# Aggregation split into two column halves, with the residual add and layer-norm statistics taken per half

A Trainium2 kernel in raw Bass, reviewed for correctness before it was run.

## The reference

~~~python
import numpy as np
import jax
import jax.numpy as jnp
def _softmax(x, axis=-1):
    return jax.nn.softmax(x, axis=axis)
def _gelu(x):
    return jax.nn.gelu(x, approximate=True)
def _silu(x):
    return jax.nn.silu(x)
def _sigmoid(x):
    return jax.nn.sigmoid(x)
def _layernorm(x, axis=-1, eps=1e-5):
    m = jnp.mean(x, axis=axis, keepdims=True)
    v = jnp.var(x, axis=axis, keepdims=True)
    return (x - m) / jnp.sqrt(v + eps)
def _scatter_add(tgt, idx, src, axis=0):
    return tgt.at[idx].add(src)
def _segment_sum(src, seg, n):
    return jax.ops.segment_sum(src, seg, n)
kernel_name = 'mk_adj_resnorm_d1_adj_512_8852c8'
def setup_inputs(seed: int = 0):
    np.random.seed(seed)
    _w = jnp.asarray
    def _rec_inputs():
        import jax
        import jax.numpy as jnp
        _gk = jax.random.key(seed)
        x = -0.000929 + 1 * jax.random.normal(jax.random.fold_in(_gk, 1), (8, 2048, 512), jnp.float32)
        _a = jax.random.bernoulli(jax.random.fold_in(_gk, 2), 0.0078125, (2048, 2048))
        adj = _a.astype(jnp.int32)
        return x, adj
    x, adj = _rec_inputs()
    def _L0_gnn_setup():
        import jax, jax.numpy as jnp
        import numpy as np
        B, K, DIN, DOUT = (32, 64, 512, 512)
        key = jax.random.key(seed)
        k1, k2, k3, k4 = jax.random.split(key, 4)
        x = jax.random.normal(k1, (B, K, DIN), dtype=jnp.float32)
        adj = jax.random.randint(k2, (K, K), 0, 2, dtype=jnp.int32)
        W = jax.random.normal(k3, (DOUT, 2 * DIN), dtype=jnp.float32) * 0.02
        b = jax.random.normal(k4, (DOUT,), dtype=jnp.float32) * 0.02
        return {'x': x, 'adj': adj, 'W': W, 'b': b}
    _L0_gnn_all = _L0_gnn_setup()
    _L0_gnn_in = {k: v for k, v in _L0_gnn_all.items() if k in ('W', 'b', )}
    del _L0_gnn_all
    return {
        "x": x,
        "adj": adj,
        "L0_gnn_W": _L0_gnn_in["W"],
        "L0_gnn_b": _L0_gnn_in["b"],
    }
def reference(x, adj, L0_gnn_W, L0_gnn_b):
    import jax
    import jax.numpy as jnp
    def _L0_gnn_ref(x, adj, W, b):
        import jax, jax.numpy as jnp
        import numpy as np
        B, K, DIN, DOUT = (32, 64, 512, 512)
        Din = x.shape[-1]
        Wi, Wj = (W[:, :Din], W[:, Din:])
        mi = jnp.einsum('bkd,od->bko', x, Wi)
        mj = jnp.einsum('bkd,od->bko', x, Wj)
        a = adj.astype(x.dtype)
        deg = a.sum(axis=1)
        out = deg[None, :, None] * (mi + b) + jnp.einsum('ij,bjo->bio', a, mj)
        return out
    x = _layernorm(x + _L0_gnn_ref(x, adj, L0_gnn_W, L0_gnn_b), axis=-1)
    return x
_drawn_inputs = setup_inputs
def setup_inputs(seed=0):
    import zlib
    import numpy as np
    out = dict(_drawn_inputs(seed))
    spreads = {}
    factors = {}
    for name, (base, spread) in spreads.items():
        noise = np.random.default_rng([zlib.crc32(name.encode()), seed]).standard_normal(out[name].shape)
        drawn = base * np.exp(spread * noise) if base else spread * noise
        out[name] = jnp.asarray(drawn.astype(out[name].dtype))
    for name, factor in factors.items():
        out[name] = (out[name] * factor).astype(out[name].dtype)
    return out
~~~

## The kernel before

This version passed the check below.

~~~python
import concourse.bass as bass
from concourse import mybir
from contextlib import ExitStack
def bass_adj_resnorm(nc, x, xt, adjt, wt, b, out):
    fp32 = mybir.dt.float32
    fp32r = mybir.dt.float32r
    bf16 = mybir.dt.bfloat16
    i32 = mybir.dt.int32
    u32 = mybir.dt.uint32
    i8 = mybir.dt.int8
    ALU = mybir.AluOpType
    ACT = mybir.ActivationFunctionType
    AX = mybir.AxisListType
    NB, N, D = x.shape
    DO = wt.shape[2]
    P = 128
    NT = N // P
    DK = D // P
    IB = N // DO
    TPB = DO // P
    GT = 4
    AB = 4
    NG = NT // GT
    NP = NT // 2
    TILES = NB * NT
    WARM_UP = 48
    LN = 7
    EPS = 1e-5
    HI_BITS = 0xFFFFF000
    S = 4096.0
    x_tiles = x.rearrange("b (t p) d -> (b t) p d", p=P)
    out_tiles = out.rearrange("b (t p) d -> (b t) p d", p=P)
    ctx = ExitStack()
    with ctx:
        def sb(name, shape, dt):
            return ctx.enter_context(nc.sbuf_tensor(name, shape, dt))
        def pb(name):
            return ctx.enter_context(nc.psum_tensor(name, [P, 512], fp32))
        def sem(name):
            return ctx.enter_context(nc.semaphore(name))
        mi_dram = nc.dram_tensor("mi_dram", [TILES, P, DO], fp32, kind="Internal").ap()
        adjT8 = sb("adjT8", [P, NT, N], i8)
        adjT = [sb(f"adjT{s}", [P, NT, P], fp32r) for s in range(2)]
        mj_hi = sb("mj_hi", [P, NT, DO], fp32r)
        mj_lo = sb("mj_lo", [P, NT, DO], fp32r)
        W_hi = sb("W_hi", [P, 2 * DK, DO], fp32r)
        W_lo = sb("W_lo", [P, 2 * DK, DO], fp32r)
        W_df = sb("W_df", [P, 2 * DK, DO], fp32r)
        x_raw = [sb(f"x_raw{s}", [P, D], fp32) for s in range(2)]
        x_top = sb("x_top", [P, D], fp32)
        x_hi = [sb(f"x_hi{s}", [P, D], fp32r) for s in range(2)]
        x_lo = [sb(f"x_lo{s}", [P, D], fp32r) for s in range(2)]
        x_df = [sb(f"x_df{s}", [P, D], fp32r) for s in range(2)]
        cross = [sb(f"cross{h}", [P, DO], fp32) for h in range(2)]
        mj = sb("mj", [P, DO], fp32)
        mi = sb("mi", [P, DO], fp32)
        mi_in = [sb(f"mi_in{s}", [P, DO], fp32) for s in range(2)]
        r = [sb(f"r{s}", [P, D], fp32) for s in range(GT)]
        adj_in = [sb(f"adj_in{s}", [P, DO], i32) for s in range(AB)]
        deg_part = sb("deg_part", [P, DO], fp32)
        bias = sb("bias", [P, DO], fp32)
        deg = sb("deg", [P, NT], fp32)
        ones = sb("ones", [P, 2], fp32)
        warm = sb("warm", [P, P], bf16)
        stats = sb("stats", [P, 6], fp32)
        mean_var = sb("mean_var", [P, 2], fp32)
        var_eps = sb("var_eps", [P, 1], fp32)
        std = sb("std", [P, 1], fp32)
        inv0 = sb("inv0", [P, 1], fp32)
        newton = sb("newton", [P, 2], fp32)
        inv_std = sb("inv_std", [P, 1], fp32)
        main_ps = [pb(f"main_ps{h}") for h in range(2)]
        cross_ps = [pb(f"cross_ps{h}") for h in range(2)]
        agg_ps = [pb(f"agg_ps{s}") for s in range(2)]
        deg_ps = pb("deg_ps")
        w_stage = [r[0], r[1], r[2], r[3], mi_in[0], mi_in[1], deg_part, mi]
        w_top = [mj, cross[1]]
        w_loaded = [sem(f"w_loaded{c}") for c in range(2 * DK)]
        w_top_ready = sem("w_top_ready")
        w_hi_ready = sem("w_hi_ready")
        w_lo_ready = sem("w_lo_ready")
        w_ready = sem("w_ready")
        b_loaded = sem("b_loaded")
        x_loaded = [sem(f"x_loaded{s}") for s in range(2)]
        x_top_ready = sem("x_top_ready")
        x_rest_ready = sem("x_rest_ready")
        x_parts_ready = sem("x_parts_ready")
        x_df_ready = sem("x_df_ready")
        cross_done = sem("cross_done")
        cross_ready = sem("cross_ready")
        main_done = sem("main_done")
        mj_ready = sem("mj_ready")
        mj_hi_ready = sem("mj_hi_ready")
        mj_lo_ready = sem("mj_lo_ready")
        mi_ready = sem("mi_ready")
        mi_stored = sem("mi_stored")
        mi_loaded = [sem(f"mi_loaded{s}") for s in range(2)]
        r_loaded = [sem(f"r_loaded{s}") for s in range(GT)]
        adj_loaded = [sem(f"adj_loaded{s}") for s in range(AB)]
        adj_cast = sem("adj_cast")
        deg_part_ready = sem("deg_part_ready")
        deg_in_psum = sem("deg_in_psum")
        deg_ready = sem("deg_ready")
        adjT_ready = sem("adjT_ready")
        zeroed = sem("zeroed")
        mib_ready = sem("mib_ready")
        res_ready = sem("res_ready")
        agg_done = sem("agg_done")
        sum_ready = sem("sum_ready")
        ln_step = sem("ln_step")
        std_ready = sem("std_ready")
        norm_ready = sem("norm_ready")
        out_stored = [sem(f"out_stored{s}") for s in range(GT)]
        block = ctx.enter_context(nc.Block())
        CHUNKS = IB * NT
        PROJ_CHUNKS = 2
        AGG_CHUNKS = [0, 3, 3, 3, 3, 2, 2, 4, 4, 4, 4, 0, 0, 0, 0, 0]
        def agg_chunks(i):
            first = PROJ_CHUNKS * NT + sum(AGG_CHUNKS[:i])
            return range(first, first + AGG_CHUNKS[i])
        def over_batches(eng, batch):
            batch(0)
            with eng.Fori(1, NB - 1) as bt:
                batch(bt)
            batch(NB - 1)
        def over_groups(eng, zero, final, group):
            if zero:
                for g in range(NG):
                    group(g)
            elif final:
                with eng.Fori(0, NG - 1) as g:
                    group(g)
                group(NG - 1)
            else:
                with eng.Fori(0, NG) as g:
                    group(g)
        def known(*v):
            return all(isinstance(a, int) for a in v)
        @block.sync
        def _(sp):
            def load_chunk(c):
                if c >= AB:
                    sp.wait_ge(adj_cast, c - AB + 1)
                    sp.wait_ge(deg_part_ready, c - AB + 1)
                sp.dma_start(adj_in[c % AB][:, :], adjt[c // NT, c % NT]).then_inc(adj_loaded[c % AB], 16)
            sp.dma_start(x_raw[0][:, :], xt[0]).then_inc(x_loaded[0], 16)
            for c in range(DK, 2 * DK):
                sp.dma_start(w_stage[c][:, :], wt[c]).then_inc(w_loaded[c], 16)
            sp.dma_start(x_raw[1][:, :], xt[1]).then_inc(x_loaded[1], 16)
            for c in range(DK):
                sp.dma_start(w_stage[c][:, :], wt[c]).then_inc(w_loaded[c], 16)
            sp.dma_start(bias[:, :], b.partition_broadcast(P)).then_inc(b_loaded, 16)
            for c in range(AB):
                load_chunk(c)
            def load_mi(m, u):
                sp.dma_start(mi_in[u % 2][:, :], mi_dram[m]).then_inc(mi_loaded[u % 2], 16)
            def load_r(m, u):
                sp.dma_start(r[u][:, :], x_tiles[m]).then_inc(r_loaded[u], 16)
            def batch(bt):
                zero = known(bt) and bt == 0
                base = NT * bt
                def proj(g):
                    for u in range(GT):
                        n = base + GT * g + u
                        if zero:
                            for c in range(PROJ_CHUNKS * (GT * g + u), PROJ_CHUNKS * (GT * g + u + 1)):
                                load_chunk(c + AB)
                        sp.wait_ge(mi_ready, n + 1)
                        sp.dma_start(mi_dram[n], mi[:, :]).then_inc(mi_stored, 16)
                over_groups(sp, zero, False, proj)
                sp.wait_ge(mi_stored, 16 * (base + 2))
                for u in range(2):
                    load_mi(base + u, u)
                for u in range(GT - 1):
                    if not zero:
                        sp.wait_ge(out_stored[u], 16 * NG * bt)
                    load_r(base + u, u)
                def agg(g):
                    for u in range(GT):
                        i = GT * g + u
                        m = base + i
                        begin = known(g) and g == 0
                        ending = known(g) and g == NG - 1
                        if begin and u == 0:
                            sp.wait_ge(mi_stored, 16 * (base + NT))
                        if not (ending and u >= GT - 2):
                            sp.wait_ge(res_ready, m + 1)
                            load_mi(m + 2, u)
                        if not (ending and u >= 1):
                            if not (zero and begin and u == 0):
                                sp.wait_ge(out_stored[(u + 3) % GT], 16 * (NG * bt + g + (u + 3) // GT))
                            load_r(m + 3, (u + 3) % GT)
                        if zero:
                            for c in agg_chunks(i):
                                if c + AB < CHUNKS:
                                    load_chunk(c + AB)
                        sp.wait_ge(norm_ready, m + 1)
                        sp.dma_start(out_tiles[m], r[u][:, :]).then_inc(out_stored[u], 16)
                agg(0)
                if zero:
                    for g in range(1, NG - 1):
                        agg(g)
                else:
                    with sp.Fori(1, NG - 1) as g:
                        agg(g)
                agg(NG - 1)
            over_batches(sp, batch)
            for u in range(GT):
                sp.wait_ge(out_stored[u], 16 * NG * NB)
        @block.gpsimd
        def _(pool):
            pool.memset(warm[:, :], 0.0).then_inc(zeroed, 1)
            pool.memset(ones[:, :], 1.0).then_inc(zeroed, 1)
            def difference(n, s):
                pool.wait_ge(x_parts_ready, 2 * n + 2)
                pool.tensor_tensor(x_df[s][:, :], x_top[:, :], x_lo[s][:, :].bitcast(fp32),
                                   ALU.subtract).then_inc(x_df_ready, 1)
            def rest_of_mj(n, t):
                pool.wait_ge(mj_hi_ready, n + 1)
                pool.tensor_tensor(mj_lo[:, bass.ds(t, 1), :].rearrange("p t d -> p (t d)"), mj[:, :],
                                   mj_hi[:, bass.ds(t, 1), :].rearrange("p t d -> p (t d)").bitcast(fp32),
                                   ALU.subtract).then_inc(mj_lo_ready, 1)
            def add_bias(m, u, turn):
                pool.wait_ge(mi_loaded[u % 2], turn)
                pool.tensor_tensor(mi_in[u % 2][:, :], mi_in[u % 2][:, :], bias[:, :], ALU.add).then_inc(mib_ready, 1)
            difference(0, 0)
            def batch(bt):
                zero = known(bt) and bt == 0
                final = known(bt) and bt == NB - 1
                def proj(g):
                    for u in range(GT):
                        n = NT * bt + GT * g + u
                        if not (final and known(g) and g == NG - 1 and u == GT - 1):
                            difference(n + 1, (u + 1) % 2)
                        rest_of_mj(n, GT * g + u)
                over_groups(pool, zero, final, proj)
                if zero:
                    pool.wait_ge(b_loaded, 16)
                with pool.Fori(0, NP) as k:
                    for u in range(2):
                        add_bias(NT * bt + 2 * k + u, u, 16 * (NP * bt + k + 1))
            over_batches(pool, batch)
        @block.tensor
        def _(pe):
            def project(n, s, h, first):
                half = 1 - h
                if first and h == 0:
                    pe.wait_ge(w_ready, DK)
                if first and h == 1:
                    pe.wait_ge(w_ready, 2 * DK)
                if h == 0:
                    pe.wait_ge(x_df_ready, n + 1)
                if not first:
                    pe.wait_ge(cross_ready, 2 * n - 1 + h)
                for k in range(DK):
                    last = nc.tensor.matmul(cross_ps[h][:, :], x_df[s][:, k * P:(k + 1) * P],
                                            W_df[:, half * DK + k, :], start=(k == 0), stop=(k == DK - 1))
                last.then_inc(cross_done, 1)
                if first and h == 0:
                    pe.wait_ge(w_hi_ready, DK)
                if first and h == 1:
                    pe.wait_ge(w_hi_ready, 2 * DK)
                if not first:
                    pe.wait_ge(mj_ready if h == 0 else mi_ready, n)
                for k in range(DK):
                    nc.tensor.matmul(main_ps[h][:, :], x_hi[s][:, k * P:(k + 1) * P],
                                     W_hi[:, half * DK + k, :], start=(k == 0), stop=False)
                    last = nc.tensor.matmul(main_ps[h][:, :], x_lo[s][:, k * P:(k + 1) * P],
                                            W_lo[:, half * DK + k, :], start=False, stop=(k == DK - 1))
                last.then_inc(main_done, 1)
            def degrees(q):
                pe.wait_ge(deg_part_ready, NT * (q + 1))
                for t in range(TPB):
                    last = nc.tensor.matmul(deg_ps[:, 2 * t:2 * t + 2], deg_part[:, t * P:(t + 1) * P], ones[:, :],
                                            start=True, stop=True)
                last.then_inc(deg_in_psum, 1)
            def aggregate(bt, i, s, first, wait_free):
                m = NT * bt + i
                if wait_free:
                    pe.wait_ge(sum_ready, m - 1)
                pe.wait_ge(adjT_ready, m + 1)
                if first:
                    pe.wait_ge(mj_lo_ready, NT * bt + NT - 1)
                for j in range(NT):
                    if first and j == NT - 1:
                        pe.wait_ge(mj_lo_ready, NT * bt + NT)
                    for part in (mj_hi, mj_lo):
                        last = nc.tensor.matmul(agg_ps[s][:, :], adjT[s][:, j, :], part[:, j, :],
                                                start=(j == 0 and part is mj_hi),
                                                stop=(j == NT - 1 and part is mj_lo))
                last.then_inc(agg_done, 1)
            def batch(bt):
                zero = known(bt) and bt == 0
                final = known(bt) and bt == NB - 1
                def proj(g):
                    for u in range(GT):
                        n = NT * bt + GT * g + u
                        for h in range(2):
                            project(n, u % 2, h, zero and known(g) and g == 0 and u == 0)
                            if zero and g == 2 and u == 0 and h == 0:
                                degrees(0)
                over_groups(pe, zero, False, proj)
                if zero:
                    for i in range(NT):
                        if i == 1:
                            degrees(1)
                        if i == 7:
                            degrees(2)
                        if i == 11:
                            degrees(3)
                        aggregate(0, i, i % 2, i == 0, i >= 2)
                else:
                    for i in range(2):
                        aggregate(bt, i, i, i == 0, True)
                    with pe.Fori(1, NP) as k:
                        for i in range(2):
                            aggregate(bt, 2 * k + i, i, False, True)
            pe.wait_ge(zeroed, 2)
            with pe.Fori(0, WARM_UP // 4) as _:
                for _ in range(4):
                    nc.tensor.matmul(agg_ps[0][:, 0:P], warm[:, :], warm[:, :], start=True, stop=True)
            over_batches(pe, batch)
        @block.scalar
        def _(act):
            def copy_w_hi(c, order):
                act.wait_ge(w_top_ready, order + 1)
                nc.scalar.activation(W_hi[:, c, :], w_top[order % 2][:, :], ACT.Copy).then_inc(w_hi_ready, 1)
            def parts(n, s):
                act.wait_ge(x_top_ready, n + 1)
                if not (known(n) and n < 2):
                    act.wait_ge(main_done, 2 * n - 2)
                nc.scalar.activation(x_hi[s][:, :], x_top[:, :], ACT.Copy).then_inc(x_parts_ready, 1)
                act.wait_ge(x_rest_ready, n + 1)
                nc.scalar.activation(x_lo[s][:, :], x_raw[s][:, :], ACT.Copy, scale=S).then_inc(x_parts_ready, 1)
            def load_x(n, s):
                act.wait_ge(x_parts_ready, 2 * n - 2)
                act.dma_start(x_raw[s][:, :], xt[n]).then_inc(x_loaded[s], 16)
            def take_cross(n, h):
                act.wait_ge(cross_done, 2 * n + 1 + h)
                if not (known(n) and n == 0):
                    act.wait_ge(mj_ready if h == 0 else mi_ready, n)
                elif h == 1:
                    act.wait_ge(w_ready, 2 * DK)
                    act.wait_ge(w_hi_ready, 2 * DK)
                nc.scalar.activation(cross[h][:, :], cross_ps[h][:, :], ACT.Copy).then_inc(cross_ready, 1)
            def top_of_mj(n, t):
                act.wait_ge(mj_ready, n + 1)
                nc.scalar.activation(mj_hi[:, bass.ds(t, 1), :].rearrange("p t d -> p (t d)"), mj[:, :],
                                     ACT.Copy).then_inc(mj_hi_ready, 1)
            def cast_chunk(c):
                s = c % AB
                act.wait_ge(adj_loaded[s], 16 * (c // AB + 1))
                q, j = c // NT, c % NT
                nc.scalar.activation(adjT8[:, j, q * DO:(q + 1) * DO], adj_in[s][:, :], ACT.Copy).then_inc(adj_cast, 1)
            def widen(i, s, chunks):
                if chunks is not None:
                    act.wait_ge(adj_cast, chunks)
                nc.scalar.activation(adjT[s][:, :, :], adjT8[:, :, bass.ds(i * P, P)], ACT.Copy).then_inc(adjT_ready, 1)
            def root(m):
                act.wait_ge(ln_step, LN * m + 3)
                nc.scalar.activation(std[:, :], var_eps[:, :], ACT.Sqrt).then_inc(std_ready, 1)
            for order in range(DK):
                copy_w_hi(DK + order, order)
            parts(0, 0)
            load_x(2, 0)
            for order in range(DK):
                copy_w_hi(order, DK + order)
            def batch(bt):
                zero = known(bt) and bt == 0
                final = known(bt) and bt == NB - 1
                def proj(g):
                    last_group = known(g) and g == NG - 1
                    for u in range(GT):
                        t = GT * g + u
                        n = NT * bt + t
                        if not (final and last_group and u == GT - 1):
                            parts(n + 1, (u + 1) % 2)
                        take_cross(n, 0)
                        if not (final and last_group and u >= GT - 3):
                            load_x(n + 3, (u + 1) % 2)
                        if zero:
                            cast_chunk(PROJ_CHUNKS * t)
                        take_cross(n, 1)
                        top_of_mj(n, t)
                        if zero:
                            cast_chunk(PROJ_CHUNKS * t + 1)
                        if last_group and u in (0, 2):
                            widen(u // 2, u // 2, NT if zero else None)
                over_groups(act, zero, True, proj)
                if zero:
                    for i in range(NT):
                        for c in agg_chunks(i):
                            cast_chunk(c)
                        if i < NT - 2:
                            act.wait_ge(agg_done, i + 1)
                            widen(i + 2, i % 2, NT * ((i + 2) // TPB + 1))
                        root(i)
                else:
                    with act.Fori(0, NP - 1) as k:
                        for i in range(2):
                            m = NT * bt + 2 * k + i
                            act.wait_ge(agg_done, m + 1)
                            widen(2 * k + i + 2, i, None)
                            root(m)
                    for i in range(2):
                        root(NT * bt + NT - 2 + i)
            over_batches(act, batch)
        @block.vector
        def _(dve):
            def split_w(c, order):
                top = w_top[order % 2]
                dve.wait_ge(w_loaded[c], 16)
                if order >= 2:
                    dve.wait_ge(w_hi_ready, order - 1)
                    dve.wait_ge(w_ready, order - 1)
                nc.vector.tensor_scalar(top[:, :].bitcast(u32), w_stage[c][:, :].bitcast(u32),
                                        HI_BITS, None, ALU.bitwise_and).then_inc(w_top_ready, 1)
                dve.wait_ge(w_top_ready, order + 1)
                nc.vector.tensor_tensor(W_lo[:, c, :], w_stage[c][:, :], top[:, :], ALU.subtract).then_inc(w_lo_ready, 1)
                dve.wait_ge(w_lo_ready, order + 1)
                nc.vector.scalar_tensor_tensor(W_df[:, c, :], top[:, :], 1.0 / S, W_lo[:, c, :].bitcast(fp32),
                                               ALU.mult, ALU.subtract).then_inc(w_ready, 1)
            def split_x(n, s, turn):
                dve.wait_ge(x_loaded[s], turn)
                if not (known(n) and n == 0):
                    dve.wait_ge(x_parts_ready, 2 * n)
                    dve.wait_ge(x_df_ready, n)
                nc.vector.tensor_scalar(x_top[:, :].bitcast(u32), x_raw[s][:, :].bitcast(u32),
                                        HI_BITS, None, ALU.bitwise_and).then_inc(x_top_ready, 1)
                dve.wait_ge(x_top_ready, n + 1)
                nc.vector.tensor_tensor(x_raw[s][:, :], x_raw[s][:, :], x_top[:, :],
                                        ALU.subtract).then_inc(x_rest_ready, 1)
            def combine_mj(n):
                dve.wait_ge(main_done, 2 * n + 1)
                dve.wait_ge(cross_ready, 2 * n + 1)
                if not (known(n) and n == 0):
                    dve.wait_ge(mj_lo_ready, n)
                else:
                    dve.wait_ge(w_hi_ready, 2 * DK)
                nc.vector.scalar_tensor_tensor(mj[:, :], main_ps[0][:, :], 1.0 + 1.0 / S, cross[0][:, :],
                                               ALU.mult, ALU.subtract).then_inc(mj_ready, 1)
            def combine_mi(n):
                dve.wait_ge(main_done, 2 * n + 2)
                dve.wait_ge(cross_ready, 2 * n + 2)
                if not (known(n) and n == 0):
                    dve.wait_ge(mi_stored, 16 * n)
                nc.vector.scalar_tensor_tensor(mi[:, :], main_ps[1][:, :], 1.0 + 1.0 / S, cross[1][:, :],
                                               ALU.mult, ALU.subtract).then_inc(mi_ready, 1)
            def count_chunk(c):
                s = c % AB
                dve.wait_ge(adj_loaded[s], 16 * (c // AB + 1))
                if c == 0:
                    dve.wait_ge(w_ready, 2 * DK)
                if c % NT == 0:
                    if c:
                        dve.wait_ge(deg_in_psum, c // NT)
                    nc.vector.tensor_copy(deg_part[:, :], adj_in[s][:, :]).then_inc(deg_part_ready, 1)
                else:
                    dve.wait_ge(deg_part_ready, c)
                    nc.vector.tensor_tensor(deg_part[:, :], deg_part[:, :], adj_in[s][:, :],
                                            ALU.add).then_inc(deg_part_ready, 1)
            def take_degrees(q):
                dve.wait_ge(deg_in_psum, q + 1)
                nc.vector.tensor_copy(deg[:, q * TPB:(q + 1) * TPB],
                                      deg_ps[:, 0:2 * TPB].rearrange("p (t c) -> p t c", c=2)[:, :, 0]
                                      ).then_inc(deg_ready, 1)
            def residual(m, i, u, turn):
                dve.wait_ge(mib_ready, m + 1)
                dve.wait_ge(r_loaded[u], turn)
                if known(m) and m < NT:
                    dve.wait_ge(deg_ready, m // TPB + 1)
                nc.vector.scalar_tensor_tensor(r[u][:, :], mi_in[u % 2][:, :], deg[:, bass.ds(i, 1)], r[u][:, :],
                                               ALU.mult, ALU.add).then_inc(res_ready, 1)
            def normalise(m, u, s):
                dve.wait_ge(res_ready, m + 1)
                dve.wait_ge(agg_done, m + 1)
                nc.vector.tensor_tensor(r[u][:, :], agg_ps[s][:, :], r[u][:, :], ALU.add).then_inc(sum_ready, 1)
                dve.drain()
                nc.vector.bn_stats(stats[:, :], r[u][:, :]).then_inc(ln_step, 1)
                dve.drain()
                nc.vector.bn_aggr(mean_var[:, :], stats[:, :]).then_inc(ln_step, 1)
                dve.wait_ge(ln_step, LN * m + 2)
                nc.vector.tensor_scalar_add(var_eps[:, :], mean_var[:, 1:2], EPS).then_inc(ln_step, 1)
                dve.wait_ge(std_ready, m + 1)
                nc.vector.reciprocal(inv0[:, :], std[:, :]).then_inc(ln_step, 1)
                dve.wait_ge(ln_step, LN * m + 4)
                nc.vector.scalar_tensor_tensor(newton[:, 0:1], inv0[:, :], var_eps[:, :], inv0[:, :],
                                               ALU.mult, ALU.mult).then_inc(ln_step, 1)
                dve.wait_ge(ln_step, LN * m + 5)
                nc.vector.tensor_scalar(newton[:, 1:2], newton[:, 0:1], -0.5, 1.5,
                                        ALU.mult, ALU.add).then_inc(ln_step, 1)
                dve.wait_ge(ln_step, LN * m + 6)
                nc.vector.tensor_tensor(inv_std[:, :], inv0[:, :], newton[:, 1:2], ALU.mult).then_inc(ln_step, 1)
                dve.wait_ge(ln_step, LN * m + 7)
                nc.vector.tensor_scalar(r[u][:, :], r[u][:, :], mean_var[:, 0:1], inv_std[:, :],
                                        ALU.subtract, ALU.mult).then_inc(norm_ready, 1)
            split_w(DK, 0)
            split_x(0, 0, 16)
            for order in range(1, DK):
                split_w(DK + order, order)
            for order in range(DK):
                split_w(order, DK + order)
            split_x(1, 1, 16)
            def batch(bt):
                zero = known(bt) and bt == 0
                final = known(bt) and bt == NB - 1
                def proj(g):
                    for u in range(GT):
                        t = GT * g + u
                        n = NT * bt + t
                        combine_mj(n)
                        if not (final and known(g) and g == NG - 1 and u >= GT - 2):
                            split_x(n + 2, u % 2, 16 * (NP * bt + 2 * g + u // 2 + 2))
                        if zero:
                            count_chunk(PROJ_CHUNKS * t)
                        combine_mi(n)
                        if zero:
                            count_chunk(PROJ_CHUNKS * t + 1)
                        if zero and g == 3 and u == 1:
                            take_degrees(0)
                over_groups(dve, zero, final, proj)
                base = NT * bt
                residual(base, 0, 0, 16 * (NG * bt + 1))
                def agg(g):
                    for u in range(GT):
                        i = GT * g + u
                        m = base + i
                        if zero:
                            for c in agg_chunks(i):
                                count_chunk(c)
                            if i == 2:
                                take_degrees(1)
                            if i == 7:
                                take_degrees(2)
                            if i == 11:
                                take_degrees(3)
                        ending = known(g) and g == NG - 1 and u == GT - 1
                        if not ending:
                            residual(m + 1, i + 1, (u + 1) % GT, 16 * (NG * bt + g + 1 + (u + 1) // GT))
                        normalise(m, u, u % 2)
                if zero:
                    for g in range(NG):
                        agg(g)
                else:
                    with dve.Fori(0, NG - 1) as g:
                        agg(g)
                    agg(NG - 1)
            over_batches(dve, batch)
def kernel(**inputs):
    import numpy as _np
    import concourse.bacc as _bacc
    from concourse import mybir as _mybir
    from concourse.bass_utils import run_bass_kernel_spmd as _run
    x = _np.asarray(inputs["x"])
    adj = _np.asarray(inputs["adj"])
    w = _np.asarray(inputs["L0_gnn_W"])
    nb, n, d = x.shape
    do = w.shape[0]
    p = 128
    laid = {
        "x": x,
        "xt": x.reshape(nb * n // p, p, d // p, p).transpose(0, 3, 2, 1).reshape(nb * n // p, p, d),
        "adjt": adj.reshape(n // do, do, n // p, p).transpose(0, 2, 3, 1),
        "wt": w.reshape(do, 2 * d // p, p).transpose(1, 2, 0),
        "b": _np.asarray(inputs["L0_gnn_b"]),
    }
    nc = _bacc.Bacc("TRN2", target_bir_lowering=False, num_devices=1, dynamic_dma_scratch_size=4096)
    arrays, args = {}, []
    for name in ("x", "xt", "adjt", "wt", "b"):
        a = _np.ascontiguousarray(laid[name])
        arrays[f"in_{name}"] = a
        args.append(nc.dram_tensor(f"in_{name}", a.shape, _mybir.dt.from_np(a.dtype), kind="ExternalInput").ap())
    args.append(nc.dram_tensor("out_0", x.shape, _mybir.dt.float32, kind="ExternalOutput").ap())
    bass_adj_resnorm(nc, *args)
    r = _run(nc, [arrays], core_ids=[0])
    return r.results[0]["out_0"]
~~~

## The change

The change lets the Vector engine begin the layer-norm epilogue of a node tile while TensorE is still aggregating it. Each tile's adjacency product is computed as two accumulation groups of 256 columns. `agg_half_done` announces the first half, so its residual add and `bn_stats` run beside the second half's matmuls. `bn_aggr` then merges the two six-value statistics, and explicit semaphore waits replace the two drains.

~~~diff
--- before.py
+++ after.py
@@ -23,9 +23,10 @@
     NG = NT // GT
     NP = NT // 2
     TILES = NB * NT
     WARM_UP = 48
-    LN = 7
+    LN = 8
+    DH = DO // 2
     EPS = 1e-5
     HI_BITS = 0xFFFFF000
     S = 4096.0
     x_tiles = x.rearrange("b (t p) d -> (b t) p d", p=P)
@@ -61,9 +62,9 @@
         bias = sb("bias", [P, DO], fp32)
         deg = sb("deg", [P, NT], fp32)
         ones = sb("ones", [P, 2], fp32)
         warm = sb("warm", [P, P], bf16)
-        stats = sb("stats", [P, 6], fp32)
+        stats = sb("stats", [P, 2, 6], fp32)
         mean_var = sb("mean_var", [P, 2], fp32)
         var_eps = sb("var_eps", [P, 1], fp32)
         std = sb("std", [P, 1], fp32)
         inv0 = sb("inv0", [P, 1], fp32)
@@ -104,9 +105,11 @@
         adjT_ready = sem("adjT_ready")
         zeroed = sem("zeroed")
         mib_ready = sem("mib_ready")
         res_ready = sem("res_ready")
+        agg_half_done = sem("agg_half_done")
         agg_done = sem("agg_done")
+        half_sum_ready = sem("half_sum_ready")
         sum_ready = sem("sum_ready")
         ln_step = sem("ln_step")
         std_ready = sem("std_ready")
         norm_ready = sem("norm_ready")
@@ -280,15 +283,19 @@
                     pe.wait_ge(sum_ready, m - 1)
                 pe.wait_ge(adjT_ready, m + 1)
                 if first:
                     pe.wait_ge(mj_lo_ready, NT * bt + NT - 1)
-                for j in range(NT):
-                    if first and j == NT - 1:
-                        pe.wait_ge(mj_lo_ready, NT * bt + NT)
-                    for part in (mj_hi, mj_lo):
-                        last = nc.tensor.matmul(agg_ps[s][:, :], adjT[s][:, j, :], part[:, j, :],
-                                                start=(j == 0 and part is mj_hi),
-                                                stop=(j == NT - 1 and part is mj_lo))
+                for half in range(2):
+                    cols = slice(DH * half, DH * (half + 1))
+                    for j in range(NT):
+                        if first and half == 0 and j == NT - 1:
+                            pe.wait_ge(mj_lo_ready, NT * bt + NT)
+                        for part in (mj_hi, mj_lo):
+                            last = nc.tensor.matmul(agg_ps[s][:, cols], adjT[s][:, j, :], part[:, j, cols],
+                                                    start=(j == 0 and part is mj_hi),
+                                                    stop=(j == NT - 1 and part is mj_lo))
+                    if half == 0:
+                        last.then_inc(agg_half_done, 1)
                 last.then_inc(agg_done, 1)
             def batch(bt):
                 zero = known(bt) and bt == 0
                 final = known(bt) and bt == NB - 1
@@ -356,9 +363,9 @@
                 if chunks is not None:
                     act.wait_ge(adj_cast, chunks)
                 nc.scalar.activation(adjT[s][:, :, :], adjT8[:, :, bass.ds(i * P, P)], ACT.Copy).then_inc(adjT_ready, 1)
             def root(m):
-                act.wait_ge(ln_step, LN * m + 3)
+                act.wait_ge(ln_step, LN * m + 4)
                 nc.scalar.activation(std[:, :], var_eps[:, :], ACT.Sqrt).then_inc(std_ready, 1)
             for order in range(DK):
                 copy_w_hi(DK + order, order)
             parts(0, 0)
@@ -472,27 +479,33 @@
                 nc.vector.scalar_tensor_tensor(r[u][:, :], mi_in[u % 2][:, :], deg[:, bass.ds(i, 1)], r[u][:, :],
                                                ALU.mult, ALU.add).then_inc(res_ready, 1)
             def normalise(m, u, s):
                 dve.wait_ge(res_ready, m + 1)
+                dve.wait_ge(agg_half_done, m + 1)
+                nc.vector.tensor_tensor(r[u][:, 0:DH], agg_ps[s][:, 0:DH], r[u][:, 0:DH],
+                                        ALU.add).then_inc(half_sum_ready, 1)
+                dve.wait_ge(half_sum_ready, m + 1)
+                nc.vector.bn_stats(stats[:, 0, :], r[u][:, 0:DH]).then_inc(ln_step, 1)
                 dve.wait_ge(agg_done, m + 1)
-                nc.vector.tensor_tensor(r[u][:, :], agg_ps[s][:, :], r[u][:, :], ALU.add).then_inc(sum_ready, 1)
-                dve.drain()
-                nc.vector.bn_stats(stats[:, :], r[u][:, :]).then_inc(ln_step, 1)
-                dve.drain()
-                nc.vector.bn_aggr(mean_var[:, :], stats[:, :]).then_inc(ln_step, 1)
+                nc.vector.tensor_tensor(r[u][:, DH:DO], agg_ps[s][:, DH:DO], r[u][:, DH:DO],
+                                        ALU.add).then_inc(sum_ready, 1)
+                dve.wait_ge(sum_ready, m + 1)
+                nc.vector.bn_stats(stats[:, 1, :], r[u][:, DH:DO]).then_inc(ln_step, 1)
                 dve.wait_ge(ln_step, LN * m + 2)
+                nc.vector.bn_aggr(mean_var[:, :], stats[:, :, :]).then_inc(ln_step, 1)
+                dve.wait_ge(ln_step, LN * m + 3)
                 nc.vector.tensor_scalar_add(var_eps[:, :], mean_var[:, 1:2], EPS).then_inc(ln_step, 1)
                 dve.wait_ge(std_ready, m + 1)
                 nc.vector.reciprocal(inv0[:, :], std[:, :]).then_inc(ln_step, 1)
-                dve.wait_ge(ln_step, LN * m + 4)
+                dve.wait_ge(ln_step, LN * m + 5)
                 nc.vector.scalar_tensor_tensor(newton[:, 0:1], inv0[:, :], var_eps[:, :], inv0[:, :],
                                                ALU.mult, ALU.mult).then_inc(ln_step, 1)
-                dve.wait_ge(ln_step, LN * m + 5)
+                dve.wait_ge(ln_step, LN * m + 6)
                 nc.vector.tensor_scalar(newton[:, 1:2], newton[:, 0:1], -0.5, 1.5,
                                         ALU.mult, ALU.add).then_inc(ln_step, 1)
-                dve.wait_ge(ln_step, LN * m + 6)
+                dve.wait_ge(ln_step, LN * m + 7)
                 nc.vector.tensor_tensor(inv_std[:, :], inv0[:, :], newton[:, 1:2], ALU.mult).then_inc(ln_step, 1)
-                dve.wait_ge(ln_step, LN * m + 7)
+                dve.wait_ge(ln_step, LN * m + 8)
                 nc.vector.tensor_scalar(r[u][:, :], r[u][:, :], mean_var[:, 0:1], inv_std[:, :],
                                         ALU.subtract, ALU.mult).then_inc(norm_ready, 1)
             split_w(DK, 0)
             split_x(0, 0, 16)
~~~

## The check

The check is the build for the chip, then a run in the instruction-level simulator with its race detector on. The run must end, and the outputs must be finite and agree with the reference within bounds. The ways it can end:

A. it passes
B. a data race: two accesses to the same memory (SBUF, PSUM or DRAM) that nothing orders, a PSUM bank conflict among them
C. a semaphore race: a wait that different increments can meet, or an increment or clear that is not ordered with a wait and can change what the wait sees
D. deadlock or hang: instructions wait on each other for ever, whether the build finds the cycle, the simulator stops, or the run times out
E. NaN or inf turns up in an output or on the way
F. wrong values: finite, but they differ from the reference by more than the check allows
G. a read of memory that was never written or still holds another tile's data, or an access out of bounds
H. the build refuses the kernel: no space, an operand or instruction that the hardware rules do not allow, or a check of the builder such as low-precision accumulation
I. the chip stops the program with an error

## The review, before the run

**PSUM: `agg_ps[s]` (least trust).** `pb` allocates `[P, 512]` fp32, which is 2 KiB per partition and exactly one bank. Both halves, `agg_ps[s][:, cols]` with `cols` 0:256 and then 256:512, lie in that bank on all 128 partitions.

PE issues 32 matmuls for half 0 (NT = 16, two parts) and attaches `last.then_inc(agg_half_done, 1)`. It then goes straight on to 32 matmuls into columns 256:512, with no wait between the halves. DVE passes `dve.wait_ge(agg_half_done, m + 1)` and reads `agg_ps[s][:, 0:DH]`. Nothing orders that read against the second half's writes; overlapping them is the aim of the change.

The bytes are disjoint but the bank and quadrants are the same. The Trainium skill's PSUM page says a TensorE write and a VectorE access to one bank × quadrant must not coincide, even at disjoint columns. The hardware raises a collision and the reader can get wrong data.

The window is wide. Half 1 streams 32 × 256 = 8192 columns, at least 3.4 µs at 2.4 GHz. The half read is about 376 cycles at 0.96 GHz, roughly 0.4 µs.

The old code read only after `agg_done`, and PE returned to that bank only after `sum_ready`. No bank was shared in time. The other PSUM tensors (`main_ps`, `cross_ps`, `deg_ps`) still follow that pattern, so the old pass says nothing in favour of this overlap.

**Written bits.** Half 1's `start=True` clears the whole bank's bits, but half 0's group is already complete and its data stays. `degrees` already starts four groups in one bank and reads them afterwards. Values are safe.

**Bank reuse.** PE waits `sum_ready >= m - 1`. DVE increments that after the second half's add for tile m-2, and the first half's add was already waited for through `half_sum_ready`. Safe.

**Counts.** `ln_step` now takes eight increments per tile: two `bn_stats`, `bn_aggr`, `var_eps`, reciprocal, two Newton steps and `inv_std`. The waits at +2, +3, +5, +6, +7 and +8, and `root` at +4, match these. The total is 8 × 128 = 1024, below the 2048 that `mi_stored` already reaches. `agg_half_done`, `half_sum_ready` and `sum_ready` each rise once per tile and are waited for at m + 1.

**Removed drains.** The add → `bn_stats` hazards are covered by `half_sum_ready` and `sum_ready`. `bn_stats` → `bn_aggr` is covered by `LN * m + 2`. The final op of tile m reads `mean_var` and `inv_std`, which tile m+1 rewrites. Before the rewrite DVE waits on `half_sum_ready` of m+1, an increment by a later instruction of the same in-order queue. The old code relied on the same ordering between `take_degrees(0)` and `degrees(1)`. Safe.

**`adjT`, `mj_hi`, `mj_lo`.** For tiles 2 to 15 of a batch `widen` comes behind a wait for `agg_done`, which follows both halves; for tiles 0 and 1 it comes behind this batch's `cross_done`, from matmuls that PE issues after every aggregate of the batch before. The last `mj_lo` slot is waited for in half 0 only, and half 1 comes later on PE. The next batch's `mj` writes depend on matmuls that PE issues after every aggregate. Safe.

**`r[u]`.** `res_ready` precedes both adds. The store still waits for `norm_ready`, and reloads for `out_stored`. Safe.

**Deadlock.** The new waits point only from DVE to earlier PE or DVE work, and PE still waits on tile m-2. No cycle.

**Shapes and space.** `bn_stats` writes `[P, 6]` slices, and `bn_aggr` takes `[P, 2, 6]`. The tensors come to about 210.5 KiB per partition; 224 KiB less the 4 KiB scratch leaves 220. PSUM still uses seven banks. The seed's `start`/`stop` flags are right for each half.

**Numerics.** Two equal counts of 256 merge to the same mean and variance, and the accumulation order over j is unchanged.

The one place not closed by a line of code is DVE reading half 0 while PE fills half 1 of the same bank. The remaining doubt is whether the detector judges PSUM by bank or by byte.

A 0.19, B 0.73, C 0.01, D 0.01, E 0.01, F 0.01, G 0.01, H 0.02, I 0.01

Forecast: B.

## The result

The version failed with a data race.

~~~text
PsumBankConflict: PSUM bank conflict (core 0): DVE READ(agg_ps0) and the earlier PE WRITE(agg_ps0) both use PSUM bank 4, partitions 0-31, and nothing orders them: the earlier instruction is PE instruction #500 and engine DVE is only synchronized with PE instructions through #468. Two engines may not access one 2048-byte PSUM bank within the same 32-partition quadrant at the same time, reads included and whether or not their bytes overlap (here partitions 0-127 on PE and 0-127 on DVE): the bank is one single-ported RAM per partition and the hardware does not arbitrate. On trn2 the NEFF runs to completion and NRT reports TRAINIUM_NC_ERROR_TYPE_PSUM_COLLISION (NRT_EXEC_COMPLETED_WITH_ERR, code 1004), a colliding read can return corrupted data and a colliding Activation or DVE write is mostly dropped; measured for every pairing of a PE write, an Activation read or write and a DVE read or write in one block, clean across quadrants and across banks. Order the two with a semaphore wait, or put them on different banks. (neuron-cc's scheduler fences such pairs, in a pass concourse does not run; Tile serializes the accesses to each PSUM bank.)
Prior Instruction I-1730 :  PE Matmult out=[dt.float32@agg_ps0_set+256:[[512, 128], [1, 256]]] in=[dt.float32r@mj_lo_set+7936:[[8192, 128], [1, 256]], dt.float32r@adjT0_set+1920:[[2048, 128], [1, 128]]] start_tensor_calc=False stop_tensor_calc=True tile_size=(128, 128) tile_position=(0, 0)  update:S[agg_done]++1
Current Instruction I-5174 : DVE TensorTensor wait:S[agg_half_done]>=1 out=[dt.float32@r0_set:[[512, 128], [1, 256]]] in=[dt.float32@agg_ps0_set:[[512, 128], [1, 256]], dt.float32@r0_set:[[512, 128], [1, 256]]] op=AluOpType.add  update:S[half_sum_ready]++1
~~~

## The repair

A later version passed the same check. Against the failing version:

~~~diff
--- before.py
+++ after.py
@@ -72,8 +72,8 @@
         inv_std = sb("inv_std", [P, 1], fp32)
         main_ps = [pb(f"main_ps{h}") for h in range(2)]
         cross_ps = [pb(f"cross_ps{h}") for h in range(2)]
-        agg_ps = [pb(f"agg_ps{s}") for s in range(2)]
-        deg_ps = pb("deg_ps")
+        agg_ps = [[pb(f"agg_ps{s}{q}") for q in range(2)] for s in range(2)]
+        deg_ps = [agg_ps[1][1], main_ps[0], main_ps[0], main_ps[0]]
         w_stage = [r[0], r[1], r[2], r[3], mi_in[0], mi_in[1], deg_part, mi]
         w_top = [mj, cross[1]]
         w_loaded = [sem(f"w_loaded{c}") for c in range(2 * DK)]
@@ -273,8 +273,11 @@
                 last.then_inc(main_done, 1)
             def degrees(q):
                 pe.wait_ge(deg_part_ready, NT * (q + 1))
+                if q:
+                    pe.wait_ge(mj_ready, NT)
+                    pe.wait_ge(deg_ready, q)
                 for t in range(TPB):
-                    last = nc.tensor.matmul(deg_ps[:, 2 * t:2 * t + 2], deg_part[:, t * P:(t + 1) * P], ones[:, :],
+                    last = nc.tensor.matmul(deg_ps[q][:, 2 * t:2 * t + 2], deg_part[:, t * P:(t + 1) * P], ones[:, :],
                                             start=True, stop=True)
                 last.then_inc(deg_in_psum, 1)
             def aggregate(bt, i, s, first, wait_free):
@@ -290,7 +293,7 @@
                         if first and half == 0 and j == NT - 1:
                             pe.wait_ge(mj_lo_ready, NT * bt + NT)
                         for part in (mj_hi, mj_lo):
-                            last = nc.tensor.matmul(agg_ps[s][:, cols], adjT[s][:, j, :], part[:, j, cols],
+                            last = nc.tensor.matmul(agg_ps[s][half][:, 0:DH], adjT[s][:, j, :], part[:, j, cols],
                                                     start=(j == 0 and part is mj_hi),
                                                     stop=(j == NT - 1 and part is mj_lo))
                     if half == 0:
@@ -308,6 +311,7 @@
                                 degrees(0)
                 over_groups(pe, zero, False, proj)
                 if zero:
+                    pe.wait_ge(deg_ready, 1)
                     for i in range(NT):
                         if i == 1:
                             degrees(1)
@@ -325,7 +329,7 @@
             pe.wait_ge(zeroed, 2)
             with pe.Fori(0, WARM_UP // 4) as _:
                 for _ in range(4):
-                    nc.tensor.matmul(agg_ps[0][:, 0:P], warm[:, :], warm[:, :], start=True, stop=True)
+                    nc.tensor.matmul(agg_ps[0][0][:, 0:P], warm[:, :], warm[:, :], start=True, stop=True)
             over_batches(pe, batch)
         @block.scalar
         def _(act):
@@ -469,7 +473,7 @@
             def take_degrees(q):
                 dve.wait_ge(deg_in_psum, q + 1)
                 nc.vector.tensor_copy(deg[:, q * TPB:(q + 1) * TPB],
-                                      deg_ps[:, 0:2 * TPB].rearrange("p (t c) -> p t c", c=2)[:, :, 0]
+                                      deg_ps[q][:, 0:2 * TPB].rearrange("p (t c) -> p t c", c=2)[:, :, 0]
                                       ).then_inc(deg_ready, 1)
             def residual(m, i, u, turn):
                 dve.wait_ge(mib_ready, m + 1)
@@ -481,16 +485,16 @@
             def normalise(m, u, s):
                 dve.wait_ge(res_ready, m + 1)
                 dve.wait_ge(agg_half_done, m + 1)
-                nc.vector.tensor_tensor(r[u][:, 0:DH], agg_ps[s][:, 0:DH], r[u][:, 0:DH],
+                nc.vector.tensor_tensor(r[u][:, 0:DH], agg_ps[s][0][:, 0:DH], r[u][:, 0:DH],
                                         ALU.add).then_inc(half_sum_ready, 1)
                 dve.wait_ge(half_sum_ready, m + 1)
                 nc.vector.bn_stats(stats[:, 0, :], r[u][:, 0:DH]).then_inc(ln_step, 1)
                 dve.wait_ge(agg_done, m + 1)
-                nc.vector.tensor_tensor(r[u][:, DH:DO], agg_ps[s][:, DH:DO], r[u][:, DH:DO],
+                nc.vector.tensor_tensor(r[u][:, DH:DO], agg_ps[s][1][:, 0:DH], r[u][:, DH:DO],
                                         ALU.add).then_inc(sum_ready, 1)
                 dve.wait_ge(sum_ready, m + 1)
                 nc.vector.bn_stats(stats[:, 1, :], r[u][:, DH:DO]).then_inc(ln_step, 1)
-                dve.wait_ge(ln_step, LN * m + 2)
+                dve.drain()
                 nc.vector.bn_aggr(mean_var[:, :], stats[:, :, :]).then_inc(ln_step, 1)
                 dve.wait_ge(ln_step, LN * m + 3)
                 nc.vector.tensor_scalar_add(var_eps[:, :], mean_var[:, 1:2], EPS).then_inc(ln_step, 1)
~~~

## Which parts matter

Each of these was run through the same check:

- the repair without its part at lines 311 to 311 (from `for i in range(NT):`) of the failing version: passed the check
- only the part of the repair at lines 276 to 293 (from `for t in range(TPB):`) of the failing version: was refused by the build ("IndexError: too many indices for AP: access pattern is 1-dimensional, but 2 were indexed /   line 312, in batch: over_groups(pe, zero, False, proj) /   line 132, in over_groups: group(g)")
- only the part of the repair at lines 328 to 472 (from `nc.tensor.matmul(agg_ps[0][:, 0:P], warm[:, :], warm[:, :], start=True`) of the failing version: was refused by the build ("IndexError: too many indices for AP: access pattern is 1-dimensional, but 2 were indexed /   line 587, in kernel: bass_adj_resnorm(nc, *args) /   line 246, in bass_adj_resnorm: @block.tensor")
- only the part of the repair at lines 484 to 484 (from `nc.vector.tensor_tensor(r[u][:, 0:DH], agg_ps[s][:, 0:DH], r[u][:, 0:D`) of the failing version: was refused by the build ("IndexError: too many indices for AP: access pattern is 1-dimensional, but 2 were indexed /   line 125, in over_batches: batch(0) /   line 556, in batch: agg(g)")
- only the part of the repair at lines 489 to 493 (from `nc.vector.tensor_tensor(r[u][:, DH:DO], agg_ps[s][:, DH:DO], r[u][:, D`) of the failing version: was refused by the build ("IndexError: too many indices for AP: access pattern is 1-dimensional, but 2 were indexed /   line 125, in over_batches: batch(0) /   line 556, in batch: agg(g)")
- the repair without its part at lines 75 to 76 (from `agg_ps = [pb(f"agg_ps{s}") for s in range(2)]`) of the failing version: was refused by the build ("IndexError: too many indices for AP: access pattern is 1-dimensional, but 2 were indexed /   line 591, in kernel: bass_adj_resnorm(nc, *args) /   line 246, in bass_adj_resnorm: @block.tensor")

## Why

**The fault.** `pb` gives each PSUM tensor `[P, 512]` fp32, which is 2048 bytes per partition and one whole bank. `agg_ps[s]` is therefore one bank, and the change runs both column halves in it: `nc.tensor.matmul(agg_ps[s][:, cols], ...)` with columns 0:256 and then 256:512.

PE ends half 0 with `last.then_inc(agg_half_done, 1)` and goes on to half 1 without waiting. For this tile's matmuls, DVE waits only on `dve.wait_ge(agg_half_done, m + 1)` before it reads `agg_ps[s][:, 0:DH]`. That wait covers half 0's matmuls and nothing later. The read and half 1's writes touch different bytes of the same bank and the same quadrants, and no edge joins them.

**The message.** The DVE instruction waits for `S[agg_half_done]>=1` and writes `r0`, so it is tile m = 0. The PE write goes to `agg_ps0_set+256`, so it is half 1. Its operands start at `mj_lo_set+7936` = 15·512 + 256 and `adjT0_set+1920` = 15·128, which gives j = 15, and it increments `agg_done`. It is the last matmul of half 1 of tile 0.

Each half has 16·2 = 32 matmuls, and 500 − 468 = 32. DVE is thus ordered with PE exactly through the end of half 0, and the 32 matmuls after that are unordered. Bank 4 follows two `main_ps` and two `cross_ps` banks. The conflict is one of ordering, so it appears at the first tile.

**The repair.** `agg_ps = [[pb(f"agg_ps{s}{q}") ...` gives each half its own bank. The matmul writes `agg_ps[s][half][:, 0:DH]`, and the two adds read `agg_ps[s][0]` and `agg_ps[s][1]`. DVE's early read and PE's half 1 are now in different banks, and the overlap is kept. This cures the fault and does not merely quiet the check. Reuse stays safe, because PE still waits on `sum_ready`, which follows both reads.

The `deg_ps` edits follow from the bank budget. Two main, two cross, four aggregate and one degree tensor would make nine banks where there are eight. `degrees(0)` now borrows `agg_ps[1][1]` and the later ones borrow `main_ps[0]`, with waits on `mj_ready` and `deg_ready` to order the sharing. The budget is arithmetic; a nine-bank build was not run. The warm-up line only follows the new indexing.

**What the part runs decide.** The repair without `pe.wait_ge(deg_ready, 1)` at line 311 passed, so that line is not needed for this check. The code agrees: `agg_ps[1][1]` is first written by an aggregate at i = 1, and `degrees(1)` just before it already waits for `deg_ready` to reach 1.

The other part runs were refused by the build, because list indexing and plain tensors were mixed. They show that the bank split and its uses must change together, but they do not separate the effects.

**Not settled.** `dve.drain()` in place of `dve.wait_ge(ln_step, LN * m + 2)` touches no PSUM and does not bear on this conflict. No run isolates it, and nothing shown says the replaced wait was wrong. The new `mj_ready` and `deg_ready` waits in `degrees` were not tested one by one either.

## On a chip

Yes, it would very likely do harm: the Trainium skill's PSUM page reports that a TensorE write overlapping a VectorE read in one bank × quadrant raises `PSUM_COLLISION` (status 1004), disjoint columns included, and that the reader mostly gets wrong data. Here PE issues half 1's 32 matmuls with no wait after the matmul whose increment releases the read, so overlap is what the code aims for. No run of this kernel on a chip is shown.

## The review in hindsight

The review forecast B with 0.73 and named the failing pair. The step that decided it was sizing `agg_ps[s]` as "exactly one bank", then asking what orders the early read against the second half: "Nothing orders that read against the second half's writes; overlapping them is the aim of the change."

It was also right not to lean on the earlier pass. It observed that the old code read only after `agg_done`, so the old kernel had never overlapped a DVE read with a PE write in one bank.

Its stated doubt, whether the detector judges "by bank or by byte", is settled by the message: conflicts count "whether or not their bytes overlap". The message reports this one conflict. The failing run alone therefore does not confirm the review's verdicts on later tiles, the `ln_step` counts and the removed drains. No run shown contradicts them.

## What to carry to other kernels

When one accumulation is split so that another engine can drain the first part early, place each part in its own PSUM bank and check the waits that guard each bank's reuse. Disjoint columns of one 2 KiB bank are not enough on the same quadrants. For every semaphore that releases an early read, list what the producing engine issues after the increment and see whether any of it lands in the bank being read. Count banks before splitting: the extra ones may have to come from another tensor, whose sharing then has to be ordered too.
